# A change to a kernel

A Trainium2 kernel in Tile for eight cores. Each change is traced through the code before it is run; then its result is given, and at the end why.

## The inputs

From the reference program:

~~~python
kernel_name = 'mk_conv_preact_d1_conv_nchw64_01a86f'
~~~

The reference program's inputs, by name, type and shape, before any split over the cores:

~~~text
x: bfloat16 [2048, 64, 16, 16]
L0_conv_w_up: bfloat16 [64, 64, 4, 4]
L0_conv_b_up: bfloat16 [64]
L0_conv_w_left: bfloat16 [64, 64, 4, 4]
L0_conv_b_left: bfloat16 [64]
L0_conv_w_right: bfloat16 [64, 64, 4, 4]
L0_conv_b_right: bfloat16 [64]
~~~

## The kernel

This version passes the check below.

~~~python
import numpy as np
import concourse.bass as bass
from concourse import mybir
from concourse.libnrt import PhysicalAddress, logical_to_physical_core_id, get_dma_mask_from_physical
F32 = mybir.dt.float32
BF16 = mybir.dt.bfloat16
ACT = mybir.ActivationFunctionType
OP = mybir.AluOpType
ET = mybir.EngineType
N_ARMS = 128
ROUNDS = [2, 4, 5] + [8] * 16
OWN = 8
SLOTS = 4
STREAMS = 3
PF = 4
XBUFS = 5
PER = sum(ROUNDS)
PER0 = sum(ROUNDS[:OWN])
assert 7 * PER + PER0 == 1024
TAPS = {
    "up": [(0, 0), (0, 1), (1, 1), (2, 1), (2, 2)],
    "left": [(1, 1), (2, 0), (2, 1), (2, 2), (3, 1)],
    "right": [(1, 1), (2, 1), (2, 2), (2, 3), (3, 3)],
}
CONVS = ["up", "left", "right"]
ORG = {"up": (0, 0), "left": (1, 0), "right": (1, 1)}
ADDS = {
    "up": [(2, 0, 3, 2, 1, 6), (3, 0, 2, 2, 1, 6), (1, 1, 2, 6, 3, 3)],
    "left": [(2, 0, 2, 2, 1, 6), (3, 1, 2, 2, 1, 6), (1, 1, 2, 5, 2, 4), (0, 1, 2, 7, 4, 2)],
    "right": [(2, 0, 2, 2, 1, 6), (3, 0, 2, 2, 1, 6), (1, 0, 2, 5, 3, 4), (0, 1, 2, 7, 3, 2), (4, 7, 1, 0, 0, 1)],
}
WRAPS = [
    (6 * 18 + 0, 6 * 18 + 12, 37, 4),
    (6 * 18 + 13, 6 * 18 + 1, 37, 4),
    (7 * 18 + 13, 7 * 18 + 1, 74, 2),
    (1 * 18 + 5, 13 * 18 + 5, 20, 4),
    (1 * 18 + 3, 13 * 18 + 15, 17, 4),
    (14 * 18 + 16, 2 * 18 + 4, 17, 4),
    (14 * 18 + 5, 2 * 18 + 5, 20, 4),
    (4 * 18 + 10, 16 * 18 + 10, 1, 1),
    (14 * 18 + 6, 2 * 18 + 6, 1, 1),
    (4 * 18 + 1, 16 * 18 + 13, 1, 1),
    (14 * 18 + 15, 2 * 18 + 3, 1, 1),
]
def input_shard_spec():
    return {}
def view(ap, off, dims):
    return bass.AP(ap.tensor, ap.offset + off, [ap.ap[0], *dims])
class Arm:
    def __init__(self, arm):
        self.rank = arm.logical % 8
        base = arm.logical - self.rank
        phys = [logical_to_physical_core_id(base + q, arm.node_id_4) for q in range(8)]
        masks = [get_dma_mask_from_physical(phys[q], phys[0]) for q in range(8)]
        root = PhysicalAddress.from_phys(phys[0], node_id=arm.node_id_4)
        self.to_root = dict(pid=root.pnc, routing_id=root.rid, dma_engine_mask=masks[self.rank])
        self.incs = [bin(m).count("1") for m in masks]
def kernel(tc, ins, outs):
    nc = tc.nc
    x, out = ins["x"], outs[0]
    xv = x[:, :, :, :].rearrange("(j b) c h w -> (b c) j (h w)", b=2)
    ov = out[:, :, :, :].rearrange("(j b) c h w -> (b c) j (h w)", b=2)
    import ml_dtypes
    eye = nc.inline_tensor(np.eye(64, dtype=ml_dtypes.bfloat16), name="eye")
    R = len(ROUNDS)
    offs = [sum(ROUNDS[:k]) for k in range(R)]
    def at(r, k):
        o = (PER0 + (r - 1) * PER if r else 0) + offs[k]
        return slice(o, o + ROUNDS[k])
    with (
        tc.sbuf_pool(name="const", bufs=1) as cp,
        tc.sbuf_pool(name="xp", bufs=1) as xp,
        tc.sbuf_pool(name="recv", bufs=SLOTS) as rp,
        tc.sbuf_pool(name="small", bufs=4) as sp,
        tc.psum_pool(name="ps", bufs=2) as pp,
        tc.psum_pool(name="pst", bufs=1) as pt,
    ):
        scratch = rp.tile([128, 7, 2048], BF16, name="recv")
        wsb = scratch[0:64, :3, :]
        bsb = cp.tile([1, 3, 2, 64], BF16, name="bsb")
        eyesb = cp.tile([64, 64], BF16, name="eyesb")
        wl = cp.tile([128, 3, 5, 128], BF16, name="wl")
        ones = cp.tile([1, 512], BF16, name="ones")
        warm = cp.tile([1, 1], F32, name="warm")
        ys = [cp.tile([128, 8, 18, 18], BF16, name=f"y{i}") for i in range(3)]
        xbuf = [xp.tile([128, 8, 256], BF16, name=f"xt{i}") for i in range(XBUFS)]
        small = ROUNDS.index(8)
        xts = [cp.tile([128, P, 256], BF16, name=f"xs{P}") for P in ROUNDS[:small]]
        xts += [xbuf[i % XBUFS] for i in range(R - small)]
        def load_w(eng, v):
            wd = ins["L0_conv_w_" + CONVS[v]][:, :, :, :].rearrange("o c h w -> o (c h w)")
            eng.dma_start(
                out=wsb[:, v].rearrange("o (b f) -> o b f", b=2),
                in_=bass.AP(wd.tensor, wd.offset, [wd.ap[0], [0, 2], wd.ap[1]]),
            )
        with tc.manual_schedule(engines={ET.SP, ET.Activation}):
            nc.scalar.dma_start(out=eyesb[:], in_=eye[:])
            load_w(nc.scalar, 0)
            for arm in tc.SwitchCoreId([ET.SP], n=N_ARMS):
                nc.sync.dma_start(out=xts[0][:], in_=xv[:, at(arm.logical % 8, 0)])
            load_w(nc.sync, 1)
            load_w(nc.sync, 2)
            for arm in tc.SwitchCoreId([ET.SP], n=N_ARMS):
                r = arm.logical % 8
                for k in range(1, PF if r else OWN):
                    nc.sync.dma_start(out=xts[k][:], in_=xv[:, at(r, k)])
        for v, n in enumerate(CONVS):
            bd = ins["L0_conv_b_" + n][:]
            nc.gpsimd.dma_start(out=bsb[:, v], in_=bass.AP(bd.tensor, bd.offset, [[0, 1], [0, 2], bd.ap[0]]))
        nc.vector.memset(ones[:], 1.0)
        nc.vector.memset(warm[:], 1.0)
        nc.scalar.activation(out=warm[:], in_=warm[:], func=ACT.Sqrt)
        nc.vector.memset(wl[0:64, :, :, 64:128], 0.0)
        nc.vector.memset(wl[64:128, :, :, 0:64], 0.0)
        for i, y in enumerate(ys):
            eng = nc.vector if i == 0 else nc.gpsimd
            eng.memset(view(y[:], 0, [[324, 8], [17 * 18, 2], [1, 18]]), 0.0)
            eng.memset(view(y[:], 0, [[324, 8], [18, 18], [17, 2]]), 0.0)
        def weights(v):
            wps = pp.tile([128, 5, 64], BF16, name="wps", tag=f"cv{v}")
            for t, (a, b) in enumerate(TAPS[CONVS[v]]):
                src = view(wsb, v * 2048 + a * 4 + b, [[16, 128]])
                nc.tensor.transpose(wps[:, t], src, eyesb[:])
            for p in (0, 64):
                half = (slice(p, p + 64), v, slice(None), slice(p, p + 64))
                if v == 1:
                    nc.scalar.copy(wl[half], wps[p : p + 64])
                else:
                    nc.vector.tensor_copy(wl[half], wps[p : p + 64])
        def stats(k):
            P, xt = ROUNDS[k], xts[k]
            st = sp.tile([128, 8, 6], F32, name="st")
            for j in range(P):
                nc.vector.bn_stats(out=st[:, j], in_=xt[:, j])
            sq = sp.tile([128, 8, 2], F32, name="sq")
            mean2 = view(st[:], 1, [[6, P], [3, 2]])
            m2 = view(st[:], 2, [[6, P], [3, 2]])
            nc.vector.tensor_tensor(out=sq[:, :P], in0=mean2, in1=mean2, op=OP.mult)
            nc.vector.scalar_tensor_tensor(out=m2, in0=m2, scalar=1.0 / 128, in1=sq[:, :P], op0=OP.mult, op1=OP.add)
            hs = sp.tile([128, 8, 2], F32, name="hs")
            tot = sp.tile([128, 8, 2], F32, name="tot")
            nc.vector.tensor_tensor(out=hs[:, :P], in0=st[:, :P, 1:3], in1=st[:, :P, 4:6], op=OP.add)
            nc.vector.stream_shuffle(out=sq[:, :P], in_=hs[:, :P], mask=[i ^ 1 for i in range(32)])
            nc.vector.tensor_tensor(out=tot[:, :P], in0=hs[:, :P], in1=sq[:, :P], op=OP.add)
            var = sp.tile([128, 8], F32, name="var")
            rstd = sp.tile([128, 8], F32, name="rstd")
            nmr = sp.tile([128, 8], F32, name="nmr")
            s1, s2 = tot[:, :P, 0], tot[:, :P, 1]
            nc.vector.scalar_tensor_tensor(out=var[:, :P], in0=s1, scalar=-1.0 / 16, in1=s1, op0=OP.mult, op1=OP.mult)
            nc.vector.scalar_tensor_tensor(out=var[:, :P], in0=s2, scalar=0.25, in1=var[:, :P], op0=OP.mult, op1=OP.add)
            nc.vector.tensor_scalar(out=var[:, :P], in0=var[:, :P], scalar1=0.0, scalar2=1e-5, op0=OP.max, op1=OP.add)
            nc.scalar.activation(out=var[:, :P], in_=var[:, :P], func=ACT.Sqrt)
            nc.vector.reciprocal(rstd[:, :P], var[:, :P])
            nc.vector.scalar_tensor_tensor(
                out=nmr[:, :P], in0=s1, scalar=-0.25, in1=rstd[:, :P], op0=OP.mult, op1=OP.mult
            )
            return rstd, nmr
        def normalize(k, rstd, nmr):
            P, xt, y = ROUNDS[k], xts[k], ys[k % 3]
            for j in range(P):
                nc.scalar.activation(
                    out=y[:, j, 1:17, 1:17],
                    in_=xt[:, j].rearrange("p (h w) -> p h w", h=16),
                    func=ACT.Identity,
                    bias=nmr[:, j : j + 1],
                    scale=rstd[:, j : j + 1],
                )
            for i, (d, s, step, n) in enumerate(WRAPS):
                copy = nc.vector.tensor_copy if k == 0 and i % 2 else nc.scalar.copy
                copy(view(y[:], d, [[324, P], [step, n]]), view(y[:], s, [[324, P], [step, n]]))
        def convs(k):
            P, xt, y = ROUNDS[k], xts[k], ys[k % 3]
            pss = []
            for v, n in enumerate(CONVS):
                ps = pp.tile([128, 8, 8, 8], F32, name="cps", tag=f"cv{v}")
                pss.append(ps)
                nc.tensor.matmul(
                    ps[:, :P], bsb[:, v].rearrange("a b o -> a (b o)"), ones[:, : P * 64], start=True, stop=False
                )
                for t, (a, b) in enumerate(TAPS[n]):
                    rhs = view(y[:], a * 18 + b, [[324, P], [36, 8], [2, 8]])
                    nc.tensor.matmul(ps[:, :P], wl[:, v, t], rhs, start=False, stop=t == 4)
            return pss
        def adds(k, pss):
            P, xt = ROUNDS[k], xts[k]
            for ps, n in zip(pss, CONVS):
                r0, c0 = ORG[n]
                for i, j, rows, di, dj, w in ADDS[n]:
                    pin = view(ps[:], i * 8 + j, [[64, P], [di * 8 + dj, rows], [1, w]])
                    xio = view(
                        xt[:], (2 * i + r0) * 16 + 2 * j + c0, [[256, P], [di * 32 + dj * 2, rows], [2, w]]
                    )
                    nc.vector.tensor_tensor(out=xio, in0=xio, in1=pin, op=OP.add)
        def exchange(k):
            P, xt, f = ROUNDS[k], xts[k], k + PF
            recv = rp.tile([128, 7, 2048], BF16, name="recv")
            with tc.collective(
                replica_groups=[list(range(8))],
                shared_outs=[recv[:]],
                sems=2,
                alternate_barrier_sems=True,
                stream=f"s{k % STREAMS}",
            ) as cc:
                for arm in tc.SwitchCoreId([ET.Pool, ET.SP], n=N_ARMS):
                    me = Arm(arm)
                    r = me.rank
                    if r:
                        send = cc.remote_dma(
                            recv[:, r - 1, : P * 256],
                            xt[:, :P].rearrange("p j f -> p (j f)"),
                            remote_sem=cc.sems[r // 4],
                            **me.to_root,
                        )
                        if f < R:
                            with tc.issue_after(send.ins):
                                nc.gpsimd.dma_start(out=xts[f][:, : ROUNDS[f]], in_=xv[:, at(r, f)])
                    else:
                        cc.wait_entry_barrier(synchronizes=[recv[:]])
                        cc.wait_inc(cc.sems[0], sum(me.incs[1:4]), acquire=[recv[:, :3]])
                        cc.wait_inc(cc.sems[1], sum(me.incs[4:]), acquire=[recv[:, 3:]])
                        if k < OWN:
                            nc.sync.dma_start(out=ov[:, at(0, k)], in_=xt[:, :P])
                        for q in range(1, 8):
                            nc.sync.dma_start(
                                out=ov[:, at(q, k)],
                                in_=recv[:, q - 1, : P * 256].rearrange("p (j f) -> p j f", f=256),
                            )
        with tc.manual_schedule(engines={ET.PE, ET.DVE, ET.Activation}):
            warmup = pt.tile([128, 512], F32, name="warmup")
            for _ in range(9):
                nc.tensor.matmul(warmup[:], ones[:, :128], ones[:], start=True, stop=True)
            weights(1)
            norm = stats(0)
            weights(0)
            weights(2)
            normalize(0, *norm)
            for k in range(R):
                pss = convs(k)
                if k + 1 < R:
                    normalize(k + 1, *stats(k + 1))
                adds(k, pss)
                exchange(k)
~~~

## The check

Each version is built for the chip and then run in the instruction-level simulator with its race detector on. The run must end, and the outputs must be finite and agree with the reference within bounds. A version can fail by a data race, a semaphore race, a deadlock, NaN or inf, wrong values, a read of memory that it has not written, or a refusal by the build. The simulator fills memory that was never written with NaN and refuses most reads of bytes that still belong to an earlier tile. Tile gives a tile its slot at its first write; tiles of one tag take their slots in the order in which the code first writes them, while other ready work may be reordered; a deadlock over slots is found when the kernel is built.

## Change 1, to the kernel above

~~~diff
--- before.py
+++ after.py
@@ -8,12 +8,13 @@
 OP = mybir.AluOpType
 ET = mybir.EngineType
 N_ARMS = 128
-ROUNDS = [2, 4, 5] + [8] * 16
-OWN = 8
+ROUNDS = [2, 3, 4, 5, 7] + [8] * 15
+OWN = 7
+SMALL = 5
 SLOTS = 4
 STREAMS = 3
-PF = 4
-XBUFS = 5
+PF = 5
+XBUFS = 7
 PER = sum(ROUNDS)
 PER0 = sum(ROUNDS[:OWN])
 assert 7 * PER + PER0 == 1024
@@ -84,9 +85,8 @@
         warm = cp.tile([1, 1], F32, name="warm")
         ys = [cp.tile([128, 8, 18, 18], BF16, name=f"y{i}") for i in range(3)]
         xbuf = [xp.tile([128, 8, 256], BF16, name=f"xt{i}") for i in range(XBUFS)]
-        small = ROUNDS.index(8)
-        xts = [cp.tile([128, P, 256], BF16, name=f"xs{P}") for P in ROUNDS[:small]]
-        xts += [xbuf[i % XBUFS] for i in range(R - small)]
+        xts = [cp.tile([128, P, 256], BF16, name=f"xs{P}") for P in ROUNDS[:SMALL]]
+        xts += [xbuf[i % XBUFS] for i in range(R - SMALL)]
         def load_w(eng, v):
             wd = ins["L0_conv_w_" + CONVS[v]][:, :, :, :].rearrange("o c h w -> o (c h w)")
             eng.dma_start(
@@ -107,15 +107,20 @@
         for v, n in enumerate(CONVS):
             bd = ins["L0_conv_b_" + n][:]
             nc.gpsimd.dma_start(out=bsb[:, v], in_=bass.AP(bd.tensor, bd.offset, [[0, 1], [0, 2], bd.ap[0]]))
-        nc.vector.memset(ones[:], 1.0)
-        nc.vector.memset(warm[:], 1.0)
-        nc.scalar.activation(out=warm[:], in_=warm[:], func=ACT.Sqrt)
-        nc.vector.memset(wl[0:64, :, :, 64:128], 0.0)
-        nc.vector.memset(wl[64:128, :, :, 0:64], 0.0)
-        for i, y in enumerate(ys):
-            eng = nc.vector if i == 0 else nc.gpsimd
-            eng.memset(view(y[:], 0, [[324, 8], [17 * 18, 2], [1, 18]]), 0.0)
-            eng.memset(view(y[:], 0, [[324, 8], [18, 18], [17, 2]]), 0.0)
+        for y in ys[1:]:
+            nc.gpsimd.memset(view(y[:], 0, [[324, 8], [17 * 18, 2], [1, 18]]), 0.0)
+            nc.gpsimd.memset(view(y[:], 0, [[324, 8], [18, 18], [17, 2]]), 0.0)
+        def prepare():
+            nc.vector.memset(ones[:], 1.0)
+            nc.vector.memset(warm[:], 1.0)
+            nc.scalar.activation(out=warm[:], in_=warm[:], func=ACT.Sqrt)
+            nc.vector.memset(view(ys[0][:], 0, [[324, 2], [17 * 18, 2], [1, 18]]), 0.0)
+            nc.vector.memset(wl[0:64, :, :, 64:128], 0.0)
+            nc.vector.memset(view(ys[0][:], 0, [[324, 2], [18, 18], [17, 2]]), 0.0)
+            nc.vector.memset(wl[64:128, :, :, 0:64], 0.0)
+        def warmup(n):
+            for _ in range(n):
+                nc.tensor.matmul(heat[:], ones[:, :128], ones[:], start=True, stop=True)
         def weights(v):
             wps = pp.tile([128, 5, 64], BF16, name="wps", tag=f"cv{v}")
             for t, (a, b) in enumerate(TAPS[CONVS[v]]):
@@ -130,31 +135,42 @@
         def stats(k):
             P, xt = ROUNDS[k], xts[k]
             st = sp.tile([128, 8, 6], F32, name="st")
-            for j in range(P):
-                nc.vector.bn_stats(out=st[:, j], in_=xt[:, j])
+            return st, [lambda j=j: nc.vector.bn_stats(out=st[:, j], in_=xt[:, j]) for j in range(P)]
+        def moments(k, st):
+            P = ROUNDS[k]
             sq = sp.tile([128, 8, 2], F32, name="sq")
-            mean2 = view(st[:], 1, [[6, P], [3, 2]])
-            m2 = view(st[:], 2, [[6, P], [3, 2]])
-            nc.vector.tensor_tensor(out=sq[:, :P], in0=mean2, in1=mean2, op=OP.mult)
-            nc.vector.scalar_tensor_tensor(out=m2, in0=m2, scalar=1.0 / 128, in1=sq[:, :P], op0=OP.mult, op1=OP.add)
             hs = sp.tile([128, 8, 2], F32, name="hs")
             tot = sp.tile([128, 8, 2], F32, name="tot")
-            nc.vector.tensor_tensor(out=hs[:, :P], in0=st[:, :P, 1:3], in1=st[:, :P, 4:6], op=OP.add)
-            nc.vector.stream_shuffle(out=sq[:, :P], in_=hs[:, :P], mask=[i ^ 1 for i in range(32)])
-            nc.vector.tensor_tensor(out=tot[:, :P], in0=hs[:, :P], in1=sq[:, :P], op=OP.add)
             var = sp.tile([128, 8], F32, name="var")
             rstd = sp.tile([128, 8], F32, name="rstd")
             nmr = sp.tile([128, 8], F32, name="nmr")
+            mean2 = view(st[:], 1, [[6, P], [3, 2]])
+            m2 = view(st[:], 2, [[6, P], [3, 2]])
             s1, s2 = tot[:, :P, 0], tot[:, :P, 1]
-            nc.vector.scalar_tensor_tensor(out=var[:, :P], in0=s1, scalar=-1.0 / 16, in1=s1, op0=OP.mult, op1=OP.mult)
-            nc.vector.scalar_tensor_tensor(out=var[:, :P], in0=s2, scalar=0.25, in1=var[:, :P], op0=OP.mult, op1=OP.add)
-            nc.vector.tensor_scalar(out=var[:, :P], in0=var[:, :P], scalar1=0.0, scalar2=1e-5, op0=OP.max, op1=OP.add)
-            nc.scalar.activation(out=var[:, :P], in_=var[:, :P], func=ACT.Sqrt)
-            nc.vector.reciprocal(rstd[:, :P], var[:, :P])
-            nc.vector.scalar_tensor_tensor(
-                out=nmr[:, :P], in0=s1, scalar=-0.25, in1=rstd[:, :P], op0=OP.mult, op1=OP.mult
-            )
-            return rstd, nmr
+            sq, hs, tot, var, rstd, nmr = sq[:, :P], hs[:, :P], tot[:, :P], var[:, :P], rstd[:, :P], nmr[:, :P]
+            stt = nc.vector.scalar_tensor_tensor
+            swap = [i ^ 1 for i in range(32)]
+            def root():
+                nc.vector.tensor_scalar(out=var, in0=var, scalar1=0.0, scalar2=1e-5, op0=OP.max, op1=OP.add)
+                nc.scalar.activation(out=var, in_=var, func=ACT.Sqrt)
+            return (rstd, nmr), [
+                lambda: nc.vector.tensor_tensor(out=sq, in0=mean2, in1=mean2, op=OP.mult),
+                lambda: stt(out=m2, in0=m2, scalar=1.0 / 128, in1=sq, op0=OP.mult, op1=OP.add),
+                lambda: nc.vector.tensor_tensor(out=hs, in0=st[:, :P, 1:3], in1=st[:, :P, 4:6], op=OP.add),
+                lambda: nc.vector.stream_shuffle(out=sq, in_=hs, mask=swap),
+                lambda: nc.vector.tensor_tensor(out=tot, in0=hs, in1=sq, op=OP.add),
+                lambda: stt(out=var, in0=s1, scalar=-1.0 / 16, in1=s1, op0=OP.mult, op1=OP.mult),
+                lambda: stt(out=var, in0=s2, scalar=0.25, in1=var, op0=OP.mult, op1=OP.add),
+                root,
+                lambda: None,
+                lambda: nc.vector.reciprocal(rstd, var),
+                lambda: stt(out=nmr, in0=s1, scalar=-0.25, in1=rstd, op0=OP.mult, op1=OP.mult),
+            ]
+        def weave(one, two):
+            for i in range(max(len(one), len(two))):
+                for steps in (one, two):
+                    if i < len(steps):
+                        steps[i]()
         def normalize(k, rstd, nmr):
             P, xt, y = ROUNDS[k], xts[k], ys[k % 3]
             for j in range(P):
@@ -183,6 +199,7 @@
             return pss
         def adds(k, pss):
             P, xt = ROUNDS[k], xts[k]
+            steps = []
             for ps, n in zip(pss, CONVS):
                 r0, c0 = ORG[n]
                 for i, j, rows, di, dj, w in ADDS[n]:
@@ -190,7 +207,10 @@
                     xio = view(
                         xt[:], (2 * i + r0) * 16 + 2 * j + c0, [[256, P], [di * 32 + dj * 2, rows], [2, w]]
                     )
-                    nc.vector.tensor_tensor(out=xio, in0=xio, in1=pin, op=OP.add)
+                    steps.append(
+                        lambda xio=xio, pin=pin: nc.vector.tensor_tensor(out=xio, in0=xio, in1=pin, op=OP.add)
+                    )
+            return steps
         def exchange(k):
             P, xt, f = ROUNDS[k], xts[k], k + PF
             recv = rp.tile([128, 7, 2048], BF16, name="recv")
@@ -215,6 +235,8 @@
                             with tc.issue_after(send.ins):
                                 nc.gpsimd.dma_start(out=xts[f][:, : ROUNDS[f]], in_=xv[:, at(r, f)])
                     else:
+                        if OWN <= f < SMALL + XBUFS:
+                            nc.gpsimd.memset(xts[f][:], 0.0)
                         cc.wait_entry_barrier(synchronizes=[recv[:]])
                         cc.wait_inc(cc.sems[0], sum(me.incs[1:4]), acquire=[recv[:, :3]])
                         cc.wait_inc(cc.sems[1], sum(me.incs[4:]), acquire=[recv[:, 3:]])
@@ -225,18 +247,33 @@
                                 out=ov[:, at(q, k)],
                                 in_=recv[:, q - 1, : P * 256].rearrange("p (j f) -> p j f", f=256),
                             )
+        heat = pt.tile([128, 512], F32, name="heat")
         with tc.manual_schedule(engines={ET.PE, ET.DVE, ET.Activation}):
-            warmup = pt.tile([128, 512], F32, name="warmup")
-            for _ in range(9):
-                nc.tensor.matmul(warmup[:], ones[:, :128], ones[:], start=True, stop=True)
-            weights(1)
-            norm = stats(0)
-            weights(0)
-            weights(2)
+            prepare()
+            warmup(8)
+            st, steps = stats(0)
+            weave(steps, [])
+            norm, steps = moments(0, st)
+            weave(steps, [])
+            for v in (1, 0, 2):
+                weights(v)
+                warmup(1)
             normalize(0, *norm)
+            warmup(3)
+            st, steps = stats(1)
+            weave(steps, [])
             for k in range(R):
-                pss = convs(k)
+                add = adds(k, convs(k))
                 if k + 1 < R:
-                    normalize(k + 1, *stats(k + 1))
-                adds(k, pss)
+                    norm, steps = moments(k + 1, st)
+                    st, more = stats(k + 2) if k + 2 < R else (None, [])
+                    if k == 0:
+                        weave(steps, add)
+                        weave(more, [])
+                    else:
+                        weave(steps, more)
+                        weave(add, [])
+                    normalize(k + 1, *norm)
+                else:
+                    weave(add, [])
                 exchange(k)
~~~

### Trace

1. The diff, hunk by hunk.
   - Constants: 20 rounds `[2, 3, 4, 5, 7] + [8] * 15`, OWN 7, SMALL 5, PF 5, XBUFS 7.
   - `xts`: five small tiles xs2, xs3, xs4, xs5, xs7, then `xbuf[i % 7]`.
   - Setup: `ys[1:]` borders stay on GpSimd. The other memsets move into `prepare()`, where `ys[0]` gets `[[324, 2], ...]` patterns. `warmup(n)` writes `heat`.
   - `stats` is split into `stats` and `moments`, which return lists of steps. `weave` is new.
   - `adds` returns steps.
   - `exchange`: the root arm gains `nc.gpsimd.memset(xts[f][:], 0.0)`.
   - Main sequence: `heat` in pool `pt`, more warmups, `stats` run two rounds ahead.

2. Constants. PER = 21 + 120 = 141 and PER0 = 21 + 16 = 37, so 7 × 141 + 37 = 1024 and the assert holds. Space per partition: four recv slots 114688, ys 15552, seven xbufs 28672, small x tiles 21 × 512 = 10752, wl 3840, and the rest under 5 KiB. That is about 177 KB against roughly 208 KiB usable, so there is room.

3. PSUM. Tags cv0, cv1, cv2 with two slots of one bank each take 6 banks, and `heat` is 128 × 512 fp32, one bank. Seven of eight are used. `heat` is bound before `warmup` is called. Each warmup matmul has start and stop, and nothing reads it.

4. Do the x buffers get written before they are read? On ranks 1 to 7, `range(1, PF)` loads rounds 1 to 4, and exchange(k) loads f = k + 5, so round 5 arrives in exchange(0) and round 19 in exchange(14). `stats(k + 2)` in iteration k reads what exchange(k − 3) loaded, which is earlier in the code. On the first trip, stats(2) reads xs4 from the start-up loads. In iteration 3, stats(5) reads the load of exchange(0).

5. On the root, start-up loads rounds 1 to 6, so xbuf[0] and xbuf[1]. Rounds 7 to 11 use xbuf[2] to xbuf[6]. The condition `OWN <= f < SMALL + XBUFS` is 7 <= f < 12, met at k = 2 to 6, so each of those five is zeroed. stats(7) runs in iteration 5, after exchange(2). From round 12 the root reuses old finite contents. With zeros, the variance becomes 1e-5 after `scalar2=1e-5`, the scale is finite and the result is the bias. A GpSimd memset on SBUF is legal. No gap here.

6. Does the load of round f overwrite a buffer still being sent? For k = 7, f = 12 takes xbuf[0], last used by round 5, whose exchange is two rounds back. The distance is f − 7 = k − 2. Tile derives the write-after-read dependency on the send and on the adds from the tile accesses, so the DMA waits for them.

7. Vector order. At k = 0, `weave(steps, add)` alternates moments(1) with adds(0). `convs(0)` has been issued on TensorE before, and it depends only on normalize(0), so no cycle forms. For k ≥ 1, moments(k + 1) weaves with bn_stats(k + 2), using separate `st` slots out of four. `root` issues Sqrt before `reciprocal`, with program order and Tile's dependencies between engines. The last trips: k = 18 gives `(None, [])`, and k = 19 runs only `add`. The lambdas bind `j`, `xio` and `pin` as defaults, and `moments` binds its own locals. These lists are sound.

8. Who writes the border of `ys[0]`? Before, every y got `[[324, 8], [17 * 18, 2], [1, 18]]` and `[[324, 8], [18, 18], [17, 2]]`, so all eight images. Now `ys[0]` gets `[[324, 2], [17 * 18, 2], [1, 18]]` and `[[324, 2], [18, 18], [17, 2]]`: images 0 and 1 only. Round 0 has P = 2, and that is enough for it. But `ys[k % 3]` is `ys[0]` again at k = 3 (P = 5), k = 6 (P = 8), k = 9 and so on.

9. Is the border for images 2 to 4 written elsewhere before `convs(3)`? `normalize(3)` writes `y[:, j, 1:17, 1:17]`, the interior. The wrap copies remain. Their destinations, as (row, column): (6,0), (8,1), (10,2), (12,3); (6,13), (8,14), (10,15), (12,16); (7,13), (11,15); (1,5), (2,7), (3,9), (4,11); (1,3), (2,2), (3,1), (4,0); (14,16), (15,15), (16,14), (17,13); (14,5), (15,7), (16,9), (17,11); (4,10), (14,6), (4,1), (14,15). None lies in row 0 or in column 17. In column 0 only rows 4 and 6 are written, and in row 17 only columns 11 and 13. `ys[0]` is in the `const` pool under its own name with bufs=1, so no other tile filled those bytes.

10. Are those cells read? `rhs = view(y[:], a * 18 + b, [[324, P], [36, 8], [2, 8]])` with tap (0, 0) of `up` starts at row 0, column 0, and reads row 0, columns 0, 2, ..., 14, for every image below P. With P = 5 it reads image 2 at offset 2 × 324 = 648, which no instruction wrote. Tap (2, 3) of `right` reads column 17 as well. So in round 3, TensorE takes never-written bytes as its moving operand.

11. Could the bad values stay harmless? `adds` picks outputs by `ADDS`: for `up`, i starts at 1, so row 0 is not used. At (2, 0) tap (0, 0) reads (4, 0), a wrap destination, and at (3, 0) it reads (6, 0), another one. A column of the moving operand yields only its own output column, so the NaN fill lands mainly in PSUM columns that `adds` does not pick. The outputs could therefore remain finite. The read itself still happens, however, and the check names a read of memory that the version has not written as a failure. The first read is `convs(3)`.

12. Remaining places. The transposes, `wl` halves and `ones` are written in `prepare` before their readers. The streams and semaphores of `exchange` keep their form, with 20 collectives over three streams. Nothing earlier than round 3 fails in the printed lines.

13. Weighing. One fault is certain on every schedule and every core: the border of `ys[0]` for images 2 and up is never written, and `convs(3)` reads it. NaN on the way is the neighbouring label, since the fill is NaN, but the cause is the unwritten read. The forecast is a failure on that read; a pass remains only if unused NaN columns are tolerated.

Verdict before the run: it reads memory that it has not written, or goes out of bounds (chance of passing: 13 in 100).

### Result

The version read memory that it had not written, or went out of bounds.

~~~text
concourse.bass_interp.WorkerFailure: Worker process crashed during simulation: 1 (exit code 1), 2 (exit code 1), 3 (exit code 1), 4 (exit code 1), 5 (exit code 1), 6 (exit code 1), 7 (exit code 1), 8 (exit code 1)
Worker 1 raised RuntimeError: Attempt to read data for sbuf tensor y0_118 (id: 12) accessed memory that's partially uninitialized
(The other workers' errors are in this exception's `raised`, and on stderr.)
~~~

## Trying a fix

Steps 8 to 10 found it: the message's `y0` is `ys[0]`, unwritten from offset 2 × 324 = 648 in its border. The repair must zero images 2 to 7; GpSimd beside `ys[1:]` does so and keeps the two-image Vector memsets of `prepare()`.

~~~diff
--- before.py
+++ after.py
@@ -111,4 +111,6 @@
             nc.gpsimd.memset(view(y[:], 0, [[324, 8], [17 * 18, 2], [1, 18]]), 0.0)
             nc.gpsimd.memset(view(y[:], 0, [[324, 8], [18, 18], [17, 2]]), 0.0)
+        nc.gpsimd.memset(view(ys[0][:], 2 * 324, [[324, 6], [17 * 18, 2], [1, 18]]), 0.0)
+        nc.gpsimd.memset(view(ys[0][:], 2 * 324, [[324, 6], [18, 18], [17, 2]]), 0.0)
         def prepare():
             nc.vector.memset(ones[:], 1.0)
~~~

Images 0 and 1 stay with `prepare()`, and the two new memsets cover rows 0 and 17 and columns 0 and 17 of images 2 to 7, so all 8 are written before `convs(3)`. The bytes are disjoint from the Vector memsets, and no space, bank or semaphore is added. The root's x buffers are filled by loads or by its five memsets. What remains is a second fault in the later exchanges that the early stop hid, which seems unlikely. Chance of passing: 90 in 100.

The patched version passed the check.

The pass confirms that the unwritten border was the fault; the patched version was not run on a chip. The patch cures it: the six remaining images get their zeros, and the short Vector memsets of `prepare()` stay. It gives up nothing of the change and adds two GpSimd memsets. Another place would be the two `ys[0]` patterns in `prepare()`, with 8 in place of 2, at the price of the shortened memsets.

## Why change 1 failed

The rule, from the check: every byte that a matmul's moving operand covers must have been written, whether or not its product is used. Before the change, one loop zeroed the border of all 8 images of all three y tiles, so any later round was covered whatever its image count.

A chip would be harmed too. The `right` entry `(4, 7, 1, 0, 0, 1)` picks output (4, 7), whose taps (2, 3) and (3, 3) read cells (10, 17) and (11, 17). These need the zero padding; leftover SBUF bytes would enter the result (not run).

The trace in hindsight. The forecast before the run of change 1 was right, and by the right cause. Steps 8 to 10 decided it.

Step 11 is wrong in "The outputs could therefore remain finite". The NaN fill does land mainly in PSUM columns that `adds` does not pick, but the step tested `up` only. For `right`, output (4, 7) is picked and reads (10, 17) and (11, 17), both unwritten for image 2 onward. Without the refused read, NaN would have reached the output. Step 13's "unused NaN columns" repeats this.

Step 12 is wrong in saying that `prepare` writes the transposes and the `wl` halves: it writes `ones` and only the zero halves of `wl`, while `weights` makes the transposes and the other halves, still before `convs(0)`. Step 7's "it depends only on normalize(0)" leaves out `bsb`, `ones` and `wl`, which are also written earlier, so no cycle follows.

The result settles the doubt whether such a read is tolerated: it is refused. The pass of the patched version bears out that no second fault lay behind it for this check.

To carry over. When an initialising memset is cut down to the size of a buffer's first use, list every later round that gets the same buffer and compare its image count with what was zeroed. To judge harm, trace the unwritten cells through every selected output of every convolution.
